# A change to a kernel

A Trainium2 kernel in raw Bass. Each change is traced through the code before it is run; then its result is given, and at the end why.

## The inputs

The reference program's inputs, by name, type and shape:

~~~text
x: float32 [8192, 128]
adj: float32 [8192, 8192]
L0_gnn_W: float32 [128, 128]
L0_gnn_B: float32 [128]
L0_ffn_gate_w: float32 [128, 16]
L0_ffn_gate_b: float32 [16]
L0_ffn_w1: float32 [16, 128, 256]
L0_ffn_b1: float32 [16, 256]
L0_ffn_w2: float32 [16, 256, 128]
L0_ffn_b2: float32 [16, 128]
L0_ffn_gamma: float32 [128]
L0_ffn_beta: float32 [128]
~~~

## The kernel

This version passes the check below.

~~~python
import concourse.bass as bass
from concourse import mybir
from contextlib import ExitStack
F32 = mybir.dt.float32
I32 = mybir.dt.int32
U32 = mybir.dt.uint32
ALU = mybir.AluOpType
ACT = mybir.ActivationFunctionType
AX = mybir.AxisListType
P = 128
EPS = 1e-5
TINY = 1e-18
RSQRT_BITS = 1597463007.0
RSQRT_STEPS = 3
def gnn_moe_kernel(nc, x, adj, gnn_w, gnn_b, gate_w, gate_b, w1, b1, w2, b2, gamma, beta, out):
    N, D = x.shape
    E, _, F = w1.shape
    FT = F // P
    K = 2
    TB = 4
    ROWS = TB * P
    GROUPS = N // ROWS
    JC = 1024
    CHUNKS = N // JC
    RING = 4
    PAIRS = JC // (2 * P)
    PPG = CHUNKS * PAIRS
    WSLOTS = 2
    HALF = TB // 2
    REGION = N + P
    TILES = K * N // P + E
    SPARE = E * REGION
    U = 4
    assert TILES % U == 0
    adj_v = adj.rearrange("(g b p) j -> p g b j", b=TB, p=P)
    out_v = out.rearrange("(g b p) d -> p g b d", b=TB, p=P)
    x_v = x.rearrange("(t p) d -> p t d", p=P)
    rows_in = nc.dram_tensor("rows_in", [SPARE + E * P, D], F32).ap()
    rows_out = nc.dram_tensor("rows_out", [TILES * P, D], F32).ap()
    results_v = rows_out.rearrange("(n u p) d -> p n u d", u=U, p=P)
    ctx = ExitStack()
    with ctx:
        def sb(name, shape, dt=F32):
            return ctx.enter_context(nc.sbuf_tensor(name, shape, dt))
        def sem(name):
            return ctx.enter_context(nc.semaphore(name))
        chunk = sb("chunk", [P, RING, TB, JC])
        wT = sb("wT", [P, WSLOTS, 2 * ROWS])
        msg = sb("msg", [P, N // P, D])
        xs = sb("xs", [P, N // P, D])
        w1s = sb("w1s", [P, E, F])
        w2s = sb("w2s", [P, FT, E, D])
        b1_bc = sb("b1_bc", [P, E, F])
        b2_bc = sb("b2_bc", [P, E, D])
        gws = sb("gws", [P, E])
        wgs = sb("wgs", [P, D])
        bg_bc = sb("bg_bc", [P, D])
        gb_bc = sb("gb_bc", [P, E])
        gamma_bc = sb("gamma_bc", [P, D])
        beta_bc = sb("beta_bc", [P, D])
        ident = sb("ident", [P, P])
        ones = sb("ones", [P, P])
        before = sb("before", [P, P])
        tiny = sb("tiny", [P, 1])
        minus2 = sb("minus2", [P, 1])
        zeros = sb("zeros", [P, D])
        pool_carrier = sb("pool_carrier", [1, 3])
        carrier = sb("carrier", [1, 2])
        iota_e = sb("iota_e", [P, E])
        region0 = sb("region0", [P, E])
        y = sb("y", [P, TB, D])
        yT = sb("yT", [P, ROWS])
        accT = yT
        stats = sb("stats", [P, TB, 6])
        mv = sb("mv", [P, N // P, 2])
        rstd = sb("rstd", [P, N // P])
        var = sb("var", [P, TB])
        nt = sb("nt", [P, TB])
        rs = sb("rs", [P, TB])
        logits = sb("logits", [P, TB, E])
        top8 = sb("top8", [P, TB, 8])
        idx8 = sb("idx8", [P, TB, 8], U32)
        idxf = sb("idxf", [P, TB, K])
        dv = sb("dv", [P, TB])
        ed = sb("ed", [P, TB])
        share = sb("share", [P, N // P, K])
        hot = sb("hot", [P, K, TB, E])
        both = sb("both", [P, TB, E])
        rank = sb("rank", [P, TB, E])
        picked = sb("picked", [P, K, TB, E])
        rowf = sb("rowf", [P, K, TB])
        row_now = sb("row_now", [P, K, TB], I32)
        row_all = sb("row_all", [P, GROUPS, K * TB])
        nexts = sb("nexts", [P, E])
        ends = sb("ends", [1, E], I32)
        count = sb("count", [P, E])
        tiles_of = sb("tiles_of", [P, E])
        tiles_to = [sb(f"tiles_to{i}", [P, E]) for i in range(2)]
        steps128 = sb("steps128", [P, N // P])
        tile_no = sb("tile_no", [1, TILES])
        mv_now = sb("mv_now", [P, TB, 2])
        w_tab = sb("w_tab", [1, TILES], I32)
        r_tab = sb("r_tab", [1, TILES], I32)
        ring = chunk[:, :, :, :].rearrange("p r b j -> p (r b j)")
        rin = ring[:, 0:U * D].rearrange("p (u d) -> p u d", u=U)
        rT = ring[:, 512:512 + U * P].rearrange("p (u d) -> p u d", u=U)
        hs = ring[:, 1024:1024 + U * F].rearrange("p (u f) -> p u f", u=U)
        hT = ring[:, 2048:2048 + U * F].rearrange("p (u f) -> p u f", u=U)
        ro = ring[:, 3072:3072 + U * D].rearrange("p (u d) -> p u d", u=U)
        back = [ring[:, 4096 + i * 1024:5120 + i * 1024].rearrange("p (k d) -> p k d", k=K * TB) for i in range(2)]
        zs = [ring[:, i:i + ROWS].rearrange("p (b d) -> p b d", b=TB) for i in (6144, 8192)]
        fin = [ring[:, 6656 + i * ROWS:6656 + (i + 1) * ROWS].rearrange("p (b d) -> p b d", b=TB) for i in range(2)]
        row_back = [ring[:, 7680 + i * K * TB:7680 + (i + 1) * K * TB].bitcast(I32) for i in range(2)]
        moved = ring[:, 13312:13312 + GROUPS * K * TB * (E - 1)].rearrange("p (r e) -> p r e", e=E - 1)
        move = ring[:, 15360:15360 + GROUPS * K * TB]
        many = ring[0:1, 8192:8192 + TILES * E].rearrange("p (t e) -> p t e", e=E)
        tile_e = ring[0:1, 11264:11264 + TILES]
        tile_s = ring[0:1, 11456:11456 + TILES]
        over = ring[:, 12288:12288 + E * (N // P)].rearrange("p (e k) -> p e k", e=E)
        tp = [ctx.enter_context(nc.psum_tensor(f"tp{i}", [P, 2 * ROWS], F32)) for i in range(2)]
        acc = ctx.enter_context(nc.psum_tensor("acc", [P, ROWS], F32))
        sp_ = [ctx.enter_context(nc.psum_tensor(f"spare{i}", [P, ROWS], F32)) for i in range(2)]
        misc = ctx.enter_context(nc.psum_tensor("misc", [P, ROWS], F32))
        bank_x = [tp[0][:, 0:ROWS], tp[1][:, 0:ROWS], acc[:, :], sp_[0][:, :]]
        bank_y = [tp[0][:, ROWS:2 * ROWS], tp[1][:, ROWS:2 * ROWS], misc[:, :], sp_[1][:, :]]
        loaded = [sem(f"chunk_loaded{i}") for i in range(RING)]
        weights_in = sem("weights_in")
        x_in = sem("x_in")
        masked = sem("masked")
        logged = sem("logged")
        inverted = sem("inverted")
        squared = sem("squared")
        turned = sem("turned")
        weighted = sem("weighted")
        added = sem("added")
        accT_out = sem("accT_out")
        blank = sem("blank")
        zeros_ok = sem("zeros_ok")
        const_ok = sem("const_ok")
        vec = sem("vector_step")
        ln_ready = sem("ln_ready")
        misc_full = sem("misc_full")
        misc_read = sem("misc_read")
        hot_ready = sem("hot_ready")
        diff_ready = sem("diff_ready")
        exp_ready = sem("exp_ready")
        rows_ready = sem("rows_ready")
        carried = sem("carried")
        scattered = sem("scattered")
        y_free = sem("y_free")
        table_ready = sem("table_ready")
        spare_zero = sem("spare_zero")
        padded = sem("padded")
        all_in = sem("all_in")
        rin_full = [sem(f"rin_full{u}") for u in range(U)]
        rin_turned = sem("rin_turned")
        rT_ready = sem("rT_ready")
        hid_full = sem("hid_full")
        hs_ready = sem("hs_ready")
        hid_turned = sem("hid_turned")
        hT_ready = sem("hT_ready")
        o_full = sem("o_full")
        ro_ready = sem("ro_ready")
        ro_out = sem("ro_out")
        ro_free = sem("ro_free")
        idx_ready = sem("idx_ready")
        back_in = [sem(f"back_in{i}") for i in range(2)]
        fin_ready = sem("fin_ready")
        fin_free = sem("fin_free")
        stored = [sem(f"stored{i}") for i in range(2)]
        block = ctx.enter_context(nc.Block())
        W_DMAS = 9
        POOL_CONSTS = 8
        CONSTS = POOL_CONSTS + 2
        MISC = 4
        SETUP_MISC = 2
        def row(t):
            return t.rearrange("(a d) -> a d", a=1).partition_broadcast(P)
        @block.sync
        def _(sp):
            sp.dma_start(xs[:, :, :], x_v).then_inc(x_in, 16)
            def load(g, c):
                sp.dma_start(chunk[:, c % RING, :, :],
                             adj_v[:, g, :, c * JC:(c + 1) * JC]).then_inc(loaded[c % RING], 16)
            sp.dma_start(wgs[:, :], gnn_w).then_inc(x_in, 16)
            sp.dma_start(bg_bc[:, :], row(gnn_b)).then_inc(x_in, 16)
            for c in range(RING):
                load(0, c)
            for dst, src in ((gws[:, :], gate_w),
                             (gb_bc[:, :], row(gate_b)),
                             (w1s[:, :, :], w1.rearrange("e h f -> h e f")),
                             (w2s[:, 0, :, :], w2[:, 0:P, :].rearrange("e f h -> f e h")),
                             (w2s[:, 1, :, :], w2[:, P:2 * P, :].rearrange("e f h -> f e h")),
                             (b1_bc[:, :, :].rearrange("p e f -> p (e f)"), row(b1.rearrange("e f -> (e f)"))),
                             (b2_bc[:, :, :].rearrange("p e d -> p (e d)"), row(b2.rearrange("e d -> (e d)"))),
                             (gamma_bc[:, :], row(gamma)),
                             (beta_bc[:, :], row(beta))):
                sp.dma_start(dst, src).then_inc(weights_in, 16)
            def group(g, last):
                for c in range(CHUNKS):
                    if last and c + RING >= CHUNKS:
                        break
                    sp.wait_ge(turned, (g * CHUNKS + c + 1) * PAIRS)
                    n = c + RING
                    load(g + n // CHUNKS, n % CHUNKS)
            with sp.Fori(0, GROUPS - 1) as g:
                group(g, False)
            group(GROUPS - 1, True)
            sp.wait_ge(table_ready, 1)
            sp.wait_ge(all_in, 1)
            with sp.Fori(0, TILES // U) as n:
                for u in range(U):
                    r = sp.value_load(r_tab[0:1, bass.ds(n * U + u, 1)], min_val=0, max_val=SPARE + (E - 1) * P)
                    sp.wait_ge(rin_turned, n * U + u + 1)
                    sp.dma_start(rin[:, u, :], rows_in[bass.ds(r, P), :]).then_inc(rin_full[u], 16)
            sp.sem_inc(fin_free, 2)
            with sp.Fori(0, GROUPS // 2) as n:
                for i in range(2):
                    sp.wait_ge(fin_ready, 2 * n + i + 1)
                    sp.dma_start(out_v[:, 2 * n + i, :, :], fin[i]).then_inc(stored[i], 16)
                for i in range(2):
                    sp.wait_ge(stored[i], (n + 1) * 16)
                    sp.sem_inc(fin_free, 1)
            for i in range(2):
                sp.wait_ge(stored[i], GROUPS // 2 * 16)
        @block.gpsimd
        def _(pool):
            pool.memset(ident[:, :], 0.0).then_inc(blank, 1)
            pool.memset(before[:, :], 1.0).then_inc(blank, 1)
            pool.memset(ones[:, :], 1.0).then_inc(const_ok, 1)
            pool.memset(tiny[:, :], TINY).then_inc(const_ok, 1)
            pool.memset(zeros[:, :], 0.0).then_inc(zeros_ok, 1)
            pool.memset(pool_carrier[:, :], 0.0).then_inc(zeros_ok, 1)
            pool.iota(iota_e[:, :], pattern=[[1, E]], base=0, channel_multiplier=0,
                      allow_small_or_imprecise_dtypes=True).then_inc(const_ok, 1)
            pool.iota(region0[:, :], pattern=[[REGION, E]], base=0, channel_multiplier=0,
                      allow_small_or_imprecise_dtypes=True).then_inc(const_ok, 1)
            pool.iota(steps128[:, :], pattern=[[P, N // P]], base=0, channel_multiplier=0,
                      allow_small_or_imprecise_dtypes=True).then_inc(const_ok, 1)
            pool.iota(tile_no[:, :], pattern=[[1, TILES]], base=0, channel_multiplier=0,
                      allow_small_or_imprecise_dtypes=True).then_inc(const_ok, 1)
            pool.wait_ge(blank, 2)
            pool.affine_select(out=ident[:, :], in_=ident[:, :], compare_op=ALU.not_equal, fill=1.0,
                               base=0, pattern=[[-1, P]], channel_multiplier=1).then_inc(const_ok, 1)
            pool.affine_select(out=before[:, :], in_=before[:, :], compare_op=ALU.is_gt, fill=0.0,
                               base=0, pattern=[[1, P]], channel_multiplier=-1).then_inc(const_ok, 1)
            pool.wait_ge(zeros_ok, 2)
            for e in range(E):
                pool.dma_start(rows_in[SPARE + e * P:SPARE + (e + 1) * P, :], zeros[:, :]).then_inc(spare_zero, 16)
            def carry():
                pool.tensor_tensor(pool_carrier[0:1, 0:1], pool_carrier[0:1, 1:2], pool_carrier[0:1, 2:3],
                                   ALU.mult).then_inc(carried, 1)
            pool.sem_inc(y_free, 1)
            pool.sem_inc(carried, 1)
            with pool.Fori(0, GROUPS) as g:
                pool.wait_ge(carried, g + 1)
                pool.wait_ge(rows_ready, g + 1)
                carry()
                for k in range(K):
                    for b in range(TB):
                        pool.indirect_dma_start(
                            rows_in, bass.IndirectOffsetOnAxis(row_now[:, k, b:b + 1].bitcast(U32), 0),
                            y[:, b, :], None).then_inc(scattered, 16)
                pool.wait_ge(scattered, (g + 1) * K * TB * 16)
                pool.sem_inc(y_free, 1)
            pool.wait_ge(table_ready, 1)
            with pool.Fori(0, E) as e:
                end = pool.value_load(ends[0:1, bass.ds(e, 1)], min_val=0, max_val=SPARE - P)
                pool.dma_start(rows_in[bass.ds(end, P), :], zeros[:, :]).then_inc(padded, 16)
            pool.wait_ge(padded, E * 16)
            pool.wait_ge(spare_zero, E * 16)
            pool.sem_inc(all_in, 1)
            pool.sem_inc(ro_free, 1)
            with pool.Fori(0, TILES // U) as n:
                pool.wait_ge(ro_ready, (n + 1) * U)
                pool.dma_start(results_v[:, bass.ds(n, 1), :, :].rearrange("p a u d -> p (a u) d"),
                               ro).then_inc(ro_out, 16)
                pool.wait_ge(ro_out, (n + 1) * 16)
                pool.sem_inc(ro_free, 1)
            with pool.Fori(0, GROUPS // 2) as n:
                for i in range(2):
                    pool.wait_ge(carried, GROUPS + 2 * n + i + 1)
                    pool.wait_ge(idx_ready, 2 * n + i + 1)
                    carry()
                    for kb in range(K * TB):
                        pool.indirect_dma_start(
                            back[i][:, kb, :], None, rows_out,
                            bass.IndirectOffsetOnAxis(row_back[i][:, kb:kb + 1].bitcast(U32), 0)).then_inc(back_in[i], 16)
        @block.scalar
        def _(act):
            act.preload_act_table_set("natural_log_exp_and_others")
            act.sem_inc(weighted, 2)
            act.wait_ge(const_ok, CONSTS)
            def half(c, hb):
                return chunk[:, c % RING, hb * HALF:(hb + 1) * HALF, :]
            def log_half(g, c, hb):
                act.wait_ge(masked, (g * CHUNKS + c) * 2 + hb + 1)
                act.activation(half(c, hb), half(c, hb), ACT.Ln, bias=tiny[:, 0:1]).then_inc(logged, 1)
            def invert_half(g, c, hb):
                act.wait_ge(logged, (g * CHUNKS + c) * 2 + hb + 1)
                act.activation(half(c, hb), half(c, hb), ACT.Exp, scale=-1.0).then_inc(inverted, 1)
            def weigh(g, m):
                act.wait_ge(turned, g * PPG + m + 1)
                act.wait_ge(added, g * PPG + m + 1)
                act.activation(wT[:, m % WSLOTS, :], tp[m % 2][:, :], ACT.Exp, bias=minus2[:, 0:1],
                               scale=-2.0).then_inc(weighted, 1)
            def soften(g):
                act.wait_ge(diff_ready, g + 1)
                act.activation(ed[:, :], dv[:, :], ACT.Exp).then_inc(exp_ready, 1)
            def group(g, gate, last):
                for m in range(PPG):
                    c, k = divmod(m, PAIRS)
                    weigh(g, m)
                    n = c + 2
                    if not (last and n >= CHUNKS):
                        (log_half if k < 2 else invert_half)(g + n // CHUNKS, n % CHUNKS, k % 2)
                    if gate and m == 9:
                        soften(g - 1)
            for c in range(2):
                for hb in range(2):
                    log_half(0, c, hb)
                for hb in range(2):
                    invert_half(0, c, hb)
            group(0, False, False)
            with act.Fori(1, GROUPS - 1) as g:
                group(g, True, False)
            group(GROUPS - 1, True, True)
            soften(GROUPS - 1)
            with act.Fori(0, TILES // U) as n:
                for u in range(U):
                    act.wait_ge(rin_turned, U + n * U + u + 1)
                    act.activation(rT[:, u, :], bank_x[u][:, 0:P], ACT.Copy).then_inc(rT_ready, 1)
                for u in range(U):
                    act.wait_ge(hid_turned, n * U + u + 1)
                    act.activation(hT[:, u, :], bank_x[u][:, P:P + F], ACT.Relu).then_inc(hT_ready, 1)
        @block.vector
        def _(dve):
            steps = [0]
            def plain_next():
                dve.tensor_copy(carrier[0:1, 1:2], carrier[0:1, 0:1])
            def link(ins, base, plain=False):
                steps[0] += 1
                ins.then_inc(vec, 1)
                dve.wait_ge(vec, base + steps[0])
                if plain:
                    plain_next()
            def half(c, hb):
                return chunk[:, c % RING, hb * HALF:(hb + 1) * HALF, :]
            def mask_half(g, c, hb):
                if hb == 0:
                    dve.wait_ge(loaded[c % RING], (g * (CHUNKS // RING) + c // RING + 1) * 16)
                dve.scalar_tensor_tensor(out=half(c, hb), in0=half(c, hb), scalar=1.0, in1=half(c, hb),
                                         op0=ALU.is_lt, op1=ALU.mult).then_inc(masked, 1)
            def square_half(g, c, hb):
                dve.wait_ge(inverted, (g * CHUNKS + c) * 2 + hb + 1)
                dve.scalar_tensor_tensor(out=half(c, hb), in0=half(c, hb), scalar=2.0, in1=half(c, hb),
                                         op0=ALU.subtract, op1=ALU.mult).then_inc(squared, 1)
            def rows_norm(src, dst, base, last_inc=None):
                plain_next()
                for b in range(TB):
                    ins = dve.bn_stats(stats[:, b, :], src[:, b, :])
                link(ins, base, plain=True)
                for b in range(TB):
                    ins = dve.bn_aggr(mv_now[:, b, :], stats[:, b, :])
                link(ins, base)
                link(dve.tensor_scalar(var[:, :], mv_now[:, :, 1], EPS, None, ALU.add), base)
                link(dve.tensor_scalar(rs[:, :].bitcast(I32), var[:, :].bitcast(I32), -0.5, RSQRT_BITS,
                                       ALU.mult, ALU.add), base)
                for _ in range(RSQRT_STEPS):
                    link(dve.tensor_tensor(nt[:, :], rs[:, :], rs[:, :], ALU.mult), base)
                    link(dve.tensor_tensor(nt[:, :], nt[:, :], var[:, :], ALU.mult), base)
                    link(dve.tensor_scalar(nt[:, :], nt[:, :], -0.5, 1.5, ALU.mult, ALU.add), base)
                    link(dve.tensor_tensor(rs[:, :], rs[:, :], nt[:, :], ALU.mult), base)
                ins = normalise(src, dst, mv_now, rs)
                if last_inc is None:
                    link(ins, base)
                else:
                    ins.then_inc(last_inc, 1)
            def normalise(src, dst, mvs, rss):
                for b in range(TB):
                    ins = dve.tensor_scalar(dst[:, b, :], src[:, b, :], mvs[:, b, 0:1], rss[:, b:b + 1],
                                            ALU.subtract, ALU.mult)
                return ins
            def blocks(t, g):
                return t[:, bass.ds(g * TB, TB), :] if len(t.shape) == 3 else t[:, bass.ds(g * TB, TB)]
            dve.memset(minus2[:, :], -2.0).then_inc(const_ok, 1)
            dve.memset(carrier[:, :], 0.0).then_inc(const_ok, 1)
            dve.wait_ge(const_ok, CONSTS)
            for hb in range(2):
                mask_half(0, 0, hb)
            dve.sem_inc(misc_read, 1)
            dve.wait_ge(x_in, 3 * 16)
            NORM_STEPS = 4 + 4 * RSQRT_STEPS
            with dve.Fori(0, GROUPS) as g:
                base = g * NORM_STEPS
                steps[0] = 0
                rows_norm(blocks(xs, g), y, base, ln_ready)
                dve.wait_ge(misc_full, g * SETUP_MISC + 1)
                dve.tensor_copy(yT[:, :], misc[:, :]).then_inc(misc_read, 1)
                dve.wait_ge(misc_full, g * SETUP_MISC + 2)
                dve.tensor_tensor(blocks(msg, g), misc[:, :].rearrange("p (b d) -> p b d", b=TB),
                                  bg_bc[:, :].unsqueeze(1).to_broadcast([P, TB, D]), ALU.add).then_inc(misc_read, 1)
            for c in range(1, 3):
                for hb in range(2):
                    mask_half(0, c, hb)
            for hb in range(2):
                square_half(0, 0, hb)
            dve.wait_ge(weights_in, W_DMAS * 16)
            SETUP_ALL = GROUPS * NORM_STEPS
            GATE_STEPS = 10
            dve.tensor_copy(nexts[:, :], region0[:, :]).then_inc(vec, 1)
            dve.wait_ge(vec, SETUP_ALL + 1)
            def spread(t, shape):
                return t.to_broadcast(shape)
            def gate_sum(g):
                dve.wait_ge(added, (g + 1) * PPG + WSLOTS)
                dve.tensor_copy(accT[:, :], acc[:, :]).then_inc(accT_out, 1)
            def gate_base(g):
                return SETUP_ALL + 1 + g * (NORM_STEPS + GATE_STEPS)
            def gate_rows(g):
                base = gate_base(g)
                steps[0] = 0
                dve.wait_ge(misc_full, SETUP_MISC * GROUPS + g * MISC + 1)
                dve.tensor_tensor(blocks(xs, g), misc[:, :].rearrange("p (b d) -> p b d", b=TB),
                                  blocks(xs, g), ALU.add).then_inc(misc_read, 1)
                dve.wait_ge(misc_read, 1 + SETUP_MISC * GROUPS + g * MISC + 1)
                dve.wait_ge(y_free, g + 1)
                rows_norm(blocks(xs, g), y, base, ln_ready)
                dve.tensor_copy(blocks(mv, g), mv_now[:, :, :])
                dve.tensor_copy(blocks(rstd, g), rs[:, :])
            def gate_turn(g):
                dve.wait_ge(misc_full, SETUP_MISC * GROUPS + g * MISC + 2)
                dve.tensor_copy(yT[:, :], misc[:, :]).then_inc(misc_read, 1)
            def gate_choose(g):
                base = gate_base(g)
                results = SETUP_MISC * GROUPS + g * MISC
                dve.wait_ge(misc_full, results + 3)
                dve.tensor_tensor(logits[:, :, :], misc[:, 0:TB * E].rearrange("p (b e) -> p b e", b=TB),
                                  gb_bc[:, :].unsqueeze(1).to_broadcast([P, TB, E]), ALU.add).then_inc(misc_read, 1)
                dve.wait_ge(misc_read, 1 + results + 3)
                plain_next()
                for b in range(TB):
                    ins = dve.max(top8[:, b, :], logits[:, b, :])
                link(ins, base, plain=True)
                for b in range(TB):
                    ins = dve.max_index(idx8[:, b, :], top8[:, b, :], logits[:, b, :])
                link(ins, base)
                dve.tensor_tensor(dv[:, :], top8[:, :, 1], top8[:, :, 0], ALU.subtract).then_inc(diff_ready, 1)
                link(dve.tensor_copy(idxf[:, :, :], idx8[:, :, 0:K]), base)
                for k in range(K):
                    ins = dve.tensor_tensor(hot[:, k, :, :], iota_e[:, :].unsqueeze(1).to_broadcast([P, TB, E]),
                                            idxf[:, :, k:k + 1].to_broadcast([P, TB, E]), ALU.is_equal)
                link(ins, base)
                dve.tensor_tensor(both[:, :, :], hot[:, 0, :, :], hot[:, 1, :, :], ALU.add).then_inc(hot_ready, 1)
            def gate_place(g):
                base = gate_base(g)
                dve.wait_ge(misc_full, SETUP_MISC * GROUPS + g * MISC + 4)
                dve.tensor_tensor(rank[:, :, :], misc[:, 0:TB * E].rearrange("p (b e) -> p b e", b=TB),
                                  nexts[:, :].unsqueeze(1).to_broadcast([P, TB, E]), ALU.add).then_inc(vec, 1)
                steps[0] += 1
                dve.wait_ge(vec, base + steps[0])
                dve.tensor_tensor(nexts[:, :], misc[:, TB * E:(TB + 1) * E], nexts[:, :], ALU.add).then_inc(misc_read, 1)
                link(dve.tensor_tensor(picked[:, :, :, :], hot[:, :, :, :],
                                       rank[:, :, :].unsqueeze(1).to_broadcast([P, K, TB, E]), ALU.mult), base)
                link(dve.reduce_sum(rowf[:, :, :], picked[:, :, :, :], AX.X), base)
                dve.tensor_copy(row_all[:, bass.ds(g, 1), :].rearrange("p a k -> p (a k)"),
                                rowf[:, :, :].rearrange("p k b -> p (k b)"))
                dve.tensor_copy(row_now[:, :, :], rowf[:, :, :]).then_inc(rows_ready, 1)
                dve.wait_ge(exp_ready, g + 1)
                link(dve.tensor_scalar(dv[:, :], ed[:, :], 1.0, None, ALU.add), base)
                link(dve.reciprocal(dv[:, :], dv[:, :]), base)
                mine = blocks(share, g)
                dve.tensor_copy(mine[:, :, 0], dv[:, :])
                link(dve.tensor_tensor(mine[:, :, 1], ed[:, :], dv[:, :], ALU.mult), base)
            def group(g, gate, last):
                if gate:
                    gate_sum(g - 1)
                for m in range(PPG):
                    c, k = divmod(m, PAIRS)
                    n = c + (1 if k < 2 else 3)
                    if not (last and n >= CHUNKS):
                        (square_half if k < 2 else mask_half)(g + n // CHUNKS, n % CHUNKS, k % 2)
                    if gate and m == 2:
                        gate_rows(g - 1)
                    if gate and m == 5:
                        gate_turn(g - 1)
                    if gate and m == 7:
                        gate_choose(g - 1)
                    if gate and m == 11:
                        gate_place(g - 1)
                        assert steps[0] == NORM_STEPS + GATE_STEPS
            group(0, False, False)
            with dve.Fori(1, GROUPS - 1) as g:
                group(g, True, False)
            group(GROUPS - 1, True, True)
            g = GROUPS - 1
            gate_sum(g)
            gate_rows(g)
            gate_turn(g)
            gate_choose(g)
            gate_place(g)
            base = gate_base(GROUPS)
            steps[0] = 0
            link(dve.tensor_copy(ends[:, :], nexts[0:1, :]), base)
            link(dve.tensor_tensor(count[:, :], nexts[:, :], region0[:, :], ALU.subtract), base)
            NB = N // P
            link(dve.tensor_tensor(over, count[:, :].unsqueeze(2).to_broadcast([P, E, NB]),
                                   steps128[:, :].unsqueeze(1).to_broadcast([P, E, NB]), ALU.is_gt), base)
            link(dve.reduce_sum(tiles_of[:, :], over, AX.X), base)
            upto, step = tiles_of, 1
            while step < E:
                to = tiles_to[0] if upto is not tiles_to[0] else tiles_to[1]
                dve.tensor_copy(to[:, 0:step], upto[:, 0:step])
                link(dve.tensor_tensor(to[:, step:E], upto[:, step:E], upto[:, 0:E - step], ALU.add), base)
                upto, step = to, 2 * step
            link(dve.tensor_tensor(many, upto[0:1, :].unsqueeze(1).to_broadcast([1, TILES, E]),
                                   tile_no[:, :].unsqueeze(2).to_broadcast([1, TILES, E]), ALU.is_le), base)
            link(dve.reduce_sum(tile_e, many, AX.X), base)
            link(dve.tensor_tensor(many, many, tiles_of[0:1, :].unsqueeze(1).to_broadcast([1, TILES, E]), ALU.mult), base)
            link(dve.reduce_sum(tile_s, many, AX.X), base)
            link(dve.tensor_tensor(tile_s, tile_no[:, :], tile_s, ALU.subtract), base)
            link(dve.tensor_scalar(w_tab[:, :], tile_e, float(E - 1), None, ALU.min), base)
            link(dve.tensor_scalar(tile_e, tile_e, float(REGION), None, ALU.mult), base)
            dve.scalar_tensor_tensor(out=r_tab[:, :], in0=tile_s, scalar=float(P), in1=tile_e,
                                     op0=ALU.mult, op1=ALU.add).then_inc(table_ready, 1)
            dve.wait_ge(table_ready, 1)
            link(dve.tensor_scalar(tiles_of[:, :], tiles_of[:, :], float(P), -float(REGION), ALU.mult, ALU.add), base)
            rows_flat = row_all[:, :, :].rearrange("p g k -> p (g k)")
            wide = [P, GROUPS * K * TB, E - 1]
            link(dve.tensor_tensor(moved, rows_flat.unsqueeze(2).to_broadcast(wide),
                                   region0[:, 1:E].unsqueeze(1).to_broadcast(wide), ALU.is_ge), base)
            link(dve.tensor_tensor(moved, moved, tiles_of[:, 0:E - 1].unsqueeze(1).to_broadcast(wide), ALU.mult), base)
            link(dve.reduce_sum(move, moved, AX.X), base)
            link(dve.tensor_tensor(rows_flat, rows_flat, move, ALU.add), base)
            with dve.Fori(0, TILES // U) as n:
                for u in range(U):
                    e = dve.value_load(w_tab[0:1, bass.ds(n * U + u, 1)], min_val=0, max_val=E - 1)
                    dve.wait_ge(hid_full, n * U + u + 1)
                    dve.tensor_tensor(hs[:, u, :], bank_y[u][:, P:P + F],
                                      b1_bc[:, bass.ds(e, 1), :].rearrange("p a f -> p (a f)"), ALU.add).then_inc(hs_ready, 1)
                for u in range(U):
                    e = dve.value_load(w_tab[0:1, bass.ds(n * U + u, 1)], min_val=0, max_val=E - 1)
                    dve.wait_ge(o_full, n * U + u + 1)
                    if u == 0:
                        dve.wait_ge(ro_free, n + 1)
                    dve.tensor_tensor(ro[:, u, :], bank_y[u][:, 0:D],
                                      b2_bc[:, bass.ds(e, 1), :].rearrange("p a d -> p (a d)"), ALU.add).then_inc(ro_ready, 1)
            dve.wait_ge(ro_free, TILES // U + 1)
            for i in range(2):
                dve.tensor_copy(row_back[i], row_all[:, i, :]).then_inc(idx_ready, 1)
            LIST_STEPS = steps[0]
            LAST_STEPS = NORM_STEPS + 6
            def last_stage(g, i, n, more):
                lbase = base + LIST_STEPS + g * LAST_STEPS
                steps[0] = 0
                z = zs[i]
                link(normalise(blocks(xs, g), z, blocks(mv, g), blocks(rstd, g)), lbase)
                dve.wait_ge(back_in[i], (n + 1) * K * TB * 16)
                mine = blocks(share, g)
                for k in range(K):
                    for b in range(TB):
                        ins = dve.scalar_tensor_tensor(out=z[:, b, :], in0=back[i][:, k * TB + b, :],
                                                       scalar=mine[:, b, k:k + 1], in1=z[:, b, :],
                                                       op0=ALU.mult, op1=ALU.add)
                    link(ins, lbase)
                if more:
                    dve.tensor_copy(row_back[i], row_all[:, bass.ds(g + 2, 1), :].rearrange("p a k -> p (a k)")).then_inc(idx_ready, 1)
                rows_norm(z, z, lbase)
                link(dve.tensor_tensor(z, z, gamma_bc[:, :].unsqueeze(1).to_broadcast([P, TB, D]), ALU.mult), lbase)
                link(dve.tensor_tensor(z, z, beta_bc[:, :].unsqueeze(1).to_broadcast([P, TB, D]), ALU.add), lbase)
                assert steps[0] == LAST_STEPS
                dve.wait_ge(fin_free, g + 1)
                dve.tensor_tensor(fin[i], z, blocks(xs, g), ALU.add).then_inc(fin_ready, 1)
            with dve.Fori(0, GROUPS // 2 - 1) as n:
                for i in range(2):
                    last_stage(2 * n + i, i, n, True)
            for i in range(2):
                last_stage(GROUPS - 2 + i, i, GROUPS // 2 - 1, False)
        @block.tensor
        def _(pe):
            pe.sem_inc(added, WSLOTS)
            pe.wait_ge(const_ok, CONSTS)
            pe.wait_ge(x_in, 3 * 16)
            def turn_rows():
                for b in range(TB):
                    ins = pe.transpose(misc[:, b * P:(b + 1) * P], y[:, b, :], ident[:, :])
                ins.then_inc(misc_full, 1)
            with pe.Fori(0, GROUPS) as g:
                pe.wait_ge(ln_ready, g + 1)
                turn_rows()
                pe.wait_ge(misc_read, 1 + g * SETUP_MISC + 1)
                for b in range(TB):
                    ins = pe.matmul(misc[:, b * D:(b + 1) * D], yT[:, b * P:(b + 1) * P], wgs[:, :],
                                    start=True, stop=True)
                ins.then_inc(misc_full, 1)
                pe.wait_ge(misc_read, 1 + g * SETUP_MISC + 2)
            def gate_sum(g):
                pe.wait_ge(misc_read, 1 + SETUP_MISC * GROUPS + g * MISC)
                for b in range(TB):
                    ins = pe.transpose(misc[:, b * P:(b + 1) * P], accT[:, b * P:(b + 1) * P], ident[:, :])
                ins.then_inc(misc_full, 1)
            def gate_turn(g):
                pe.wait_ge(ln_ready, GROUPS + g + 1)
                turn_rows()
            def gate_logits(g):
                pe.wait_ge(misc_read, 1 + SETUP_MISC * GROUPS + g * MISC + 2)
                for b in range(TB):
                    ins = pe.matmul(misc[:, b * E:(b + 1) * E], yT[:, b * P:(b + 1) * P], gws[:, :],
                                    start=True, stop=True)
                ins.then_inc(misc_full, 1)
            def gate_ranks(g):
                pe.wait_ge(hot_ready, g + 1)
                flat = both[:, :, :].rearrange("p b e -> p (b e)")
                pe.matmul(misc[:, 0:TB * E], before[:, :], flat, start=True, stop=False, skip_group_check=True)
                for d in range(1, TB):
                    pe.matmul(misc[:, d * E:TB * E], ones[:, :], flat[:, 0:(TB - d) * E], start=False,
                              stop=(d == TB - 1), skip_group_check=True)
                for b in range(TB):
                    ins = pe.matmul(misc[:, TB * E:(TB + 1) * E], ones[:, :], flat[:, b * E:(b + 1) * E],
                                    start=(b == 0), stop=(b == TB - 1), skip_group_check=True)
                ins.then_inc(misc_full, 1)
            def group(g, gate, last):
                def products(m):
                    pe.wait_ge(weighted, g * PPG + m + 1 + 2)
                    if gate and m == 0:
                        pe.wait_ge(accT_out, g)
                    for k in range(2):
                        n = 2 * m + k
                        ins = pe.matmul(acc[:, :], msg[:, n, :], wT[:, m % WSLOTS, k * ROWS:(k + 1) * ROWS],
                                        start=(n == 0), stop=(n == 2 * PPG - 1))
                    ins.then_inc(added, 1)
                for m in range(PPG):
                    c, k = divmod(m, PAIRS)
                    if k == 0:
                        pe.wait_ge(squared, (g * CHUNKS + c + 1) * 2)
                    pe.wait_ge(weighted, g * PPG + m + 1)
                    for t in range(2):
                        for b in range(TB):
                            j = (2 * k + t) * P
                            ins = pe.transpose(tp[m % 2][:, t * ROWS + b * P:t * ROWS + (b + 1) * P],
                                               chunk[:, c % RING, b, j:j + P], ident[:, :])
                    ins.then_inc(turned, 1)
                    if m:
                        products(m - 1)
                    if gate and m == 1:
                        gate_sum(g - 1)
                    if gate and m == 4:
                        gate_turn(g - 1)
                    if gate and m == 6:
                        gate_logits(g - 1)
                    if gate and m == 10:
                        gate_ranks(g - 1)
                products(PPG - 1)
            pe.wait_ge(weights_in, W_DMAS * 16)
            group(0, False, False)
            with pe.Fori(1, GROUPS - 1) as g:
                group(g, True, False)
            g = GROUPS - 1
            group(g, True, True)
            pe.wait_ge(accT_out, GROUPS)
            gate_sum(g)
            gate_turn(g)
            gate_logits(g)
            gate_ranks(g)
            pe.sem_inc(rin_turned, U)
            pe.wait_ge(misc_read, 1 + SETUP_MISC * GROUPS + GROUPS * MISC)
            pe.wait_ge(table_ready, 1)
            with pe.Fori(0, TILES // U) as n:
                for u in range(U):
                    pe.wait_ge(rin_full[u], (n + 1) * 16)
                    pe.transpose(bank_x[u][:, 0:P], rin[:, u, :], ident[:, :]).then_inc(rin_turned, 1)
                for u in range(U):
                    e = pe.value_load(w_tab[0:1, bass.ds(n * U + u, 1)], min_val=0, max_val=E - 1)
                    pe.wait_ge(rT_ready, n * U + u + 1)
                    pe.matmul(bank_y[u][:, P:P + F], rT[:, u, :],
                              w1s[:, bass.ds(e, 1), :].rearrange("p a f -> p (a f)"),
                              start=True, stop=True).then_inc(hid_full, 1)
                for u in range(U):
                    pe.wait_ge(hs_ready, n * U + u + 1)
                    for t in range(FT):
                        ins = pe.transpose(bank_x[u][:, P + t * P:P + (t + 1) * P], hs[:, u, t * P:(t + 1) * P],
                                           ident[:, :])
                    ins.then_inc(hid_turned, 1)
                for u in range(U):
                    e = pe.value_load(w_tab[0:1, bass.ds(n * U + u, 1)], min_val=0, max_val=E - 1)
                    pe.wait_ge(hT_ready, n * U + u + 1)
                    for t in range(FT):
                        ins = pe.matmul(bank_y[u][:, 0:D], hT[:, u, t * P:(t + 1) * P],
                                        w2s[:, t, bass.ds(e, 1), :].rearrange("p a d -> p (a d)"),
                                        start=(t == 0), stop=(t == FT - 1))
                    ins.then_inc(o_full, 1)
                pe.wait_ge(ro_ready, (n + 1) * U)
_INS = ['x', 'adj', 'L0_gnn_W', 'L0_gnn_B', 'L0_ffn_gate_w', 'L0_ffn_gate_b', 'L0_ffn_w1', 'L0_ffn_b1',
        'L0_ffn_w2', 'L0_ffn_b2', 'L0_ffn_gamma', 'L0_ffn_beta']
_OUTS = [((8192, 128), 'float32')]
def kernel(**inputs):
    import numpy as _np
    import concourse.bacc as _bacc
    from concourse import mybir as _mybir
    from concourse.bass_utils import run_bass_kernel_spmd as _run
    nc = _bacc.Bacc("TRN2", target_bir_lowering=False, num_devices=1)
    arrays, args = {}, []
    for name in _INS:
        a = _np.ascontiguousarray(inputs[name])
        arrays[f"in_{name}_dram"] = a
        args.append(nc.dram_tensor(f"in_{name}_dram", a.shape, _mybir.dt.from_np(a.dtype), kind="ExternalInput").ap())
    for i, (shape, dtype) in enumerate(_OUTS):
        dt = _mybir.dt.from_np(_np.dtype(dtype))
        args.append(nc.dram_tensor(f"out_{i}_dram", shape, dt, kind="ExternalOutput").ap())
    gnn_moe_kernel(nc, *args)
    r = _run(nc, [arrays], core_ids=[0])
    got = tuple(r.results[0][f"out_{i}_dram"] for i in range(len(_OUTS)))
    return got[0]
~~~

## The check

Each version is built for the chip and then run in the instruction-level simulator with its race detector on. The run must end, and the outputs must be finite and agree with the reference within bounds. A version can fail by a data race, a semaphore race, a deadlock, NaN or inf, wrong values, a read of memory that it has not written, or a refusal by the build. The simulator fills memory that was never written with NaN and refuses most reads of bytes that still belong to an earlier tile. The race detector takes semaphore waits and drains, with what follows from them, as order. Queue order serves between TensorE's matmuls and transposes, except in the row-tile case below; on another engine it does not order a compute instruction's write after an earlier compute instruction's read, whatever the distance. It also counts as data races, when nothing orders them, two engines on one PSUM bank and 32-partition quadrant, reads included; two matmuls from different row tiles of one tiling mode into one bank and quadrant; and two Pool instructions in which different Q7 cores both read or both write the same 16 partitions, the cores being counted from each operand's start partition. A wait on an engine's compute instruction covers its earlier compute instructions. Most reads of SBUF or PSUM bytes last written under another tensor's name are refused, padding included.

## Change 1, to the kernel above

~~~diff
--- before.py
+++ after.py
@@ -35,9 +35,11 @@
     adj_v = adj.rearrange("(g b p) j -> p g b j", b=TB, p=P)
     out_v = out.rearrange("(g b p) d -> p g b d", b=TB, p=P)
     x_v = x.rearrange("(t p) d -> p t d", p=P)
+    H = U // 2
+    TURNS = TILES // U
     rows_in = nc.dram_tensor("rows_in", [SPARE + E * P, D], F32).ap()
     rows_out = nc.dram_tensor("rows_out", [TILES * P, D], F32).ap()
-    results_v = rows_out.rearrange("(n u p) d -> p n u d", u=U, p=P)
+    results_v = rows_out.rearrange("(n u p) d -> p n u d", u=H, p=P)
     ctx = ExitStack()
     with ctx:
         def sb(name, shape, dt=F32):
@@ -161,7 +163,7 @@
         hT_ready = sem("hT_ready")
         o_full = sem("o_full")
         ro_ready = sem("ro_ready")
-        ro_out = sem("ro_out")
+        ro_out = [sem(f"ro_out{h}") for h in range(2)]
         ro_free = sem("ro_free")
         idx_ready = sem("idx_ready")
         back_in = [sem(f"back_in{i}") for i in range(2)]
@@ -270,13 +272,14 @@
             pool.wait_ge(padded, E * 16)
             pool.wait_ge(spare_zero, E * 16)
             pool.sem_inc(all_in, 1)
-            pool.sem_inc(ro_free, 1)
-            with pool.Fori(0, TILES // U) as n:
-                pool.wait_ge(ro_ready, (n + 1) * U)
-                pool.dma_start(results_v[:, bass.ds(n, 1), :, :].rearrange("p a u d -> p (a u) d"),
-                               ro).then_inc(ro_out, 16)
-                pool.wait_ge(ro_out, (n + 1) * 16)
-                pool.sem_inc(ro_free, 1)
+            pool.sem_inc(ro_free, 2)
+            with pool.Fori(0, TURNS) as n:
+                for h in range(2):
+                    pool.wait_ge(ro_ready, n * U + (h + 1) * H)
+                    pool.dma_start(results_v[:, bass.ds(2 * n + h, 1), :, :].rearrange("p a u d -> p (a u) d"),
+                                   ro[:, h * H:(h + 1) * H, :]).then_inc(ro_out[h], 16)
+                    pool.wait_ge(ro_out[h], (n + 1) * 16)
+                    pool.sem_inc(ro_free, 1)
             with pool.Fori(0, GROUPS // 2) as n:
                 for i in range(2):
                     pool.wait_ge(carried, GROUPS + 2 * n + i + 1)
@@ -326,13 +329,26 @@
                 group(g, True, False)
             group(GROUPS - 1, True, True)
             soften(GROUPS - 1)
-            with act.Fori(0, TILES // U) as n:
-                for u in range(U):
-                    act.wait_ge(rin_turned, U + n * U + u + 1)
+            def copy_rows(n, h):
+                for i in range(H):
+                    u = (h % 2) * H + i
+                    act.wait_ge(rin_turned, U + n * U + h * H + i + 1)
                     act.activation(rT[:, u, :], bank_x[u][:, 0:P], ACT.Copy).then_inc(rT_ready, 1)
-                for u in range(U):
-                    act.wait_ge(hid_turned, n * U + u + 1)
+            def relu_hidden(n, h):
+                for i in range(H):
+                    u = (h % 2) * H + i
+                    act.wait_ge(hid_turned, n * U + h * H + i + 1)
                     act.activation(hT[:, u, :], bank_x[u][:, P:P + F], ACT.Relu).then_inc(hT_ready, 1)
+            def step(n, last):
+                copy_rows(n, 1)
+                relu_hidden(n, 0)
+                if not last:
+                    copy_rows(n, 2)
+                relu_hidden(n, 1)
+            copy_rows(0, 0)
+            with act.Fori(0, TURNS - 1) as n:
+                step(n, False)
+            step(TURNS - 1, True)
         @block.vector
         def _(dve):
             steps = [0]
@@ -391,15 +407,21 @@
             dve.sem_inc(misc_read, 1)
             dve.wait_ge(x_in, 3 * 16)
             NORM_STEPS = 4 + 4 * RSQRT_STEPS
-            with dve.Fori(0, GROUPS) as g:
-                base = g * NORM_STEPS
+            def norm_group(g):
                 steps[0] = 0
-                rows_norm(blocks(xs, g), y, base, ln_ready)
+                rows_norm(blocks(xs, g), y, g * NORM_STEPS, ln_ready)
+            def keep_group(g, more):
                 dve.wait_ge(misc_full, g * SETUP_MISC + 1)
                 dve.tensor_copy(yT[:, :], misc[:, :]).then_inc(misc_read, 1)
+                if more:
+                    norm_group(g + 1)
                 dve.wait_ge(misc_full, g * SETUP_MISC + 2)
                 dve.tensor_tensor(blocks(msg, g), misc[:, :].rearrange("p (b d) -> p b d", b=TB),
                                   bg_bc[:, :].unsqueeze(1).to_broadcast([P, TB, D]), ALU.add).then_inc(misc_read, 1)
+            norm_group(0)
+            with dve.Fori(0, GROUPS - 1) as g:
+                keep_group(g, True)
+            keep_group(GROUPS - 1, False)
             for c in range(1, 3):
                 for hb in range(2):
                     mask_half(0, c, hb)
@@ -532,20 +554,35 @@
             link(dve.tensor_tensor(moved, moved, tiles_of[:, 0:E - 1].unsqueeze(1).to_broadcast(wide), ALU.mult), base)
             link(dve.reduce_sum(move, moved, AX.X), base)
             link(dve.tensor_tensor(rows_flat, rows_flat, move, ALU.add), base)
-            with dve.Fori(0, TILES // U) as n:
-                for u in range(U):
-                    e = dve.value_load(w_tab[0:1, bass.ds(n * U + u, 1)], min_val=0, max_val=E - 1)
-                    dve.wait_ge(hid_full, n * U + u + 1)
+            def expert_of(n, h, i):
+                return dve.value_load(w_tab[0:1, bass.ds(n * U + h * H + i, 1)], min_val=0, max_val=E - 1)
+            def bias_hidden(n, h):
+                for i in range(H):
+                    u = (h % 2) * H + i
+                    e = expert_of(n, h, i)
+                    dve.wait_ge(hid_full, n * U + h * H + i + 1)
                     dve.tensor_tensor(hs[:, u, :], bank_y[u][:, P:P + F],
                                       b1_bc[:, bass.ds(e, 1), :].rearrange("p a f -> p (a f)"), ALU.add).then_inc(hs_ready, 1)
-                for u in range(U):
-                    e = dve.value_load(w_tab[0:1, bass.ds(n * U + u, 1)], min_val=0, max_val=E - 1)
-                    dve.wait_ge(o_full, n * U + u + 1)
-                    if u == 0:
-                        dve.wait_ge(ro_free, n + 1)
+            def bias_output(n, h):
+                for i in range(H):
+                    u = (h % 2) * H + i
+                    e = expert_of(n, h, i)
+                    dve.wait_ge(o_full, n * U + h * H + i + 1)
+                    if i == 0:
+                        dve.wait_ge(ro_free, 2 * n + h + 1)
                     dve.tensor_tensor(ro[:, u, :], bank_y[u][:, 0:D],
                                       b2_bc[:, bass.ds(e, 1), :].rearrange("p a d -> p (a d)"), ALU.add).then_inc(ro_ready, 1)
-            dve.wait_ge(ro_free, TILES // U + 1)
+            def step(n, first):
+                bias_hidden(n, 0)
+                if not first:
+                    bias_output(n, -1)
+                bias_hidden(n, 1)
+                bias_output(n, 0)
+            step(0, True)
+            with dve.Fori(1, TURNS) as n:
+                step(n, False)
+            bias_output(TURNS, -1)
+            dve.wait_ge(ro_free, 2 * TURNS + 2)
             for i in range(2):
                 dve.tensor_copy(row_back[i], row_all[:, i, :]).then_inc(idx_ready, 1)
             LIST_STEPS = steps[0]
@@ -665,31 +702,59 @@
             pe.sem_inc(rin_turned, U)
             pe.wait_ge(misc_read, 1 + SETUP_MISC * GROUPS + GROUPS * MISC)
             pe.wait_ge(table_ready, 1)
-            with pe.Fori(0, TILES // U) as n:
-                for u in range(U):
-                    pe.wait_ge(rin_full[u], (n + 1) * 16)
+            def expert_of(n, h, i):
+                return pe.value_load(w_tab[0:1, bass.ds(n * U + h * H + i, 1)], min_val=0, max_val=E - 1)
+            def turn_tile(n, h):
+                for i in range(H):
+                    u = (h % 2) * H + i
+                    pe.wait_ge(rin_full[u], (n + 1 + h // 2) * 16)
                     pe.transpose(bank_x[u][:, 0:P], rin[:, u, :], ident[:, :]).then_inc(rin_turned, 1)
-                for u in range(U):
-                    e = pe.value_load(w_tab[0:1, bass.ds(n * U + u, 1)], min_val=0, max_val=E - 1)
-                    pe.wait_ge(rT_ready, n * U + u + 1)
+            def hidden(n, h):
+                for i in range(H):
+                    u = (h % 2) * H + i
+                    e = expert_of(n, h, i)
+                    pe.wait_ge(rT_ready, n * U + h * H + i + 1)
                     pe.matmul(bank_y[u][:, P:P + F], rT[:, u, :],
                               w1s[:, bass.ds(e, 1), :].rearrange("p a f -> p (a f)"),
                               start=True, stop=True).then_inc(hid_full, 1)
-                for u in range(U):
-                    pe.wait_ge(hs_ready, n * U + u + 1)
+            def turn_hidden(n, h):
+                for i in range(H):
+                    u = (h % 2) * H + i
+                    pe.wait_ge(hs_ready, n * U + h * H + i + 1)
                     for t in range(FT):
                         ins = pe.transpose(bank_x[u][:, P + t * P:P + (t + 1) * P], hs[:, u, t * P:(t + 1) * P],
                                            ident[:, :])
                     ins.then_inc(hid_turned, 1)
-                for u in range(U):
-                    e = pe.value_load(w_tab[0:1, bass.ds(n * U + u, 1)], min_val=0, max_val=E - 1)
-                    pe.wait_ge(hT_ready, n * U + u + 1)
+            def output(n, h, first=False):
+                for i in range(H):
+                    u = (h % 2) * H + i
+                    e = expert_of(n, h, i)
+                    if i == 0 and not first:
+                        pe.wait_ge(ro_ready, n * U + h * H + H - U)
+                    pe.wait_ge(hT_ready, n * U + h * H + i + 1)
                     for t in range(FT):
                         ins = pe.matmul(bank_y[u][:, 0:D], hT[:, u, t * P:(t + 1) * P],
                                         w2s[:, t, bass.ds(e, 1), :].rearrange("p a d -> p (a d)"),
                                         start=(t == 0), stop=(t == FT - 1))
                     ins.then_inc(o_full, 1)
-                pe.wait_ge(ro_ready, (n + 1) * U)
+            def step(n, kind):
+                hidden(n, 0)
+                turn_tile(n, 1)
+                if kind != "first":
+                    output(n, -1, kind == "second")
+                turn_hidden(n, 0)
+                hidden(n, 1)
+                if kind != "last":
+                    turn_tile(n, 2)
+                output(n, 0, kind == "first")
+                turn_hidden(n, 1)
+            turn_tile(0, 0)
+            step(0, "first")
+            step(1, "second")
+            with pe.Fori(2, TURNS - 1) as n:
+                step(n, "middle")
+            step(TURNS - 1, "last")
+            output(TURNS, -1)
 _INS = ['x', 'adj', 'L0_gnn_W', 'L0_gnn_B', 'L0_ffn_gate_w', 'L0_ffn_gate_b', 'L0_ffn_w1', 'L0_ffn_b1',
         'L0_ffn_w2', 'L0_ffn_b2', 'L0_ffn_gamma', 'L0_ffn_beta']
 _OUTS = [((8192, 128), 'float32')]
~~~

### Trace

1. Hunks in order.
- New `H = U // 2` = 2 and `TURNS = TILES // U`. `results_v` is now viewed with u=H, so n counts half-turns.
- `ro_out` becomes two semaphores.
- Pool: `ro_free` starts at 2. Each half of `ro` (2 tiles) gets its own store, wait and increment.
- ACT: `rT`/`hT` work is split into `copy_rows` and `relu_hidden` per half, skewed.
- DVE setup: `norm_group(g + 1)` moves between the `yT` copy and the `msg` add. It touches `y`, `mv_now`, `rs`, `stats`, `vec` and `ln_ready`.
- DVE expert phase: `bias_hidden` and `bias_output` per half, skewed, on `hs`, `ro` and `bank_y`.
- PE expert phase: `turn_tile`, `hidden`, `turn_hidden` and `output` per half, on `bank_x` and `bank_y`. The closing `pe.wait_ge(ro_ready, (n + 1) * U)` is removed.

2. Setup on DVE: does writing `y` for group 1 overtake PE's transposes of group 0? Before `norm_group(1)`, DVE passes `misc_full` >= 1, which the last transpose of `turn_rows` increments, so those reads of `y` are done. The write of `mv_now` after the read by `normalise` is ordered by the same wait, because PE had waited on `ln_ready` >= 1. `yT` for g=1 is written after `misc_full` >= 2, that is, after the g=0 matmuls. PE rewrites `misc` only after `misc_read` >= 2 (matmuls) and >= 3 (next transposes).

3. Setup counts: each `rows_norm` with `ln_ready` links 1+1+1+1+12 = 16 = `NORM_STEPS`. The bases are 0, 16, and so on up to 15*16. `norm_group(0)` plus loop trips 0..14 cover groups 0..15, and `keep_group(15, False)` closes. `SETUP_ALL` still agrees.

4. Store side. Call the half q = 2n+h. `bias_output(q)` waits for `ro_free` >= q+1. The value starts at 2 and gains 1 per finished store, so q=2 needs 3, which means store 0 is finished. The final wait 2*TURNS+2 means all halves are stored. Pool waits `ro_ready` >= 2q+2, and `ro_out[h]` >= (n+1)*16 is met only by its own store. With u=H, `results_v` places tile 2q+i at row block 2q+i, as before. `ro` and its view keep two dimensions plus d on both sides. This part holds.

5. The orders with q as the half number:
- PE: turn(0), then for each q: hidden(q), turn(q+1), output(q-1), turn_hidden(q).
- ACT: copy(0), then for each q: copy(q+1), relu(q).
- DVE: bias_hidden(q), then bias_output(q-1).

Deadlock? hidden(0) needs copy(0), which needs turn(0). bias_hidden(0) lets turn_hidden(0) go. copy(1) needs turn(1), which is issued before turn_hidden(0). relu(0) and bias_hidden(1) follow. output(0) needs relu(0), with its `ro_ready` wait skipped by `first`. output(2), in `step(1, "second")`, waits for 4+0+2-4 = 2, the first two outputs, which bias_output(0) supplies after bias_hidden(1). At a middle q, output(q-1) waits for 2q-4, supplied by bias_output(q-3), which needs nothing later from PE. The tail `output(TURNS, -1)` reads table index TILES-2+i, in range. No cycle is found.

6. Input side. `turn_tile(n, 2)` waits for `rin_full[u]` >= (n+2)*16, with u=0,1. SP's second load of slot 0 waits for `rin_turned` >= 5, that is, the initial 4 plus the first transpose. The order of tiles on PE (0,1,2,3,4,5, ...) equals SP's order, so counts match buffers. The last step skips turn(2*TURNS), and ACT's last step skips the matching copy.

7. Banks. `bank_x[0]` is `tp[0][:, 0:512]`, 2048 bytes, one bank. turn writes columns 0:128 and turn_hidden writes 128:384 of it. ACT reads 0:128 in `copy_rows` and 128:384 in `relu_hidden`. `bank_y[0]` is the next bank, with output at 0:128 and hidden at 128:384. PE and the reader therefore share a bank even where columns differ, and the Trainium skill's PSUM page says such accesses collide on bank and quadrant whatever the columns.

8. Is turn(2) on PE ordered after relu(0) on ACT? Step 0 on PE runs turn_hidden(0), hidden(1), turn(2), output(0).
- turn_hidden(0) increments `hid_turned` to 1 and 2, releasing `act.activation(hT[:, u, :], bank_x[u][:, P:P + F], ACT.Relu)` for u=0,1.
- hidden(1) waits for `rT_ready` >= 3 and 4, given by copy(1). ACT issues copy(1) before relu(0), so that wait covers only copy(0) and copy(1).
- turn(2) then waits for `rin_full[0]` >= 32, whose producer depends on `rin_turned` 5 only, as in step 6.
- The wait that would cover relu(0), `pe.wait_ge(hT_ready, ...)`, stands in output(0), after turn(2).

So `pe.transpose(bank_x[u][:, 0:P], ...)` for u=0 and ACT's read of `bank_x[0]` have no chain between them. Both start soon after turn_hidden(0), so real overlap is also plausible. The old loop had PE pass all `hT_ready` waits of a turn before the next turn's transposes.

9. A middle trip, q=6: hidden(6) waits for `rT_ready` up to copy(6). turn(7) writes banks of u=2,3 (`acc`, `sp_[0]`). relu(5) reads those banks and sits after copy(6) on ACT. The newest `hT_ready` wait before turn(7) is that of output(4), which covers relu(4). The hazard repeats every half.

10. `bank_y`: is hidden(2) ordered after bias_output(0)? PE has passed `hs_ready` >= 4 in turn_hidden(1), which covers bias_hidden(1). DVE issues bias_output(0) after that. hidden(2) waits for `rT_ready` >= 5, from ACT, which waited on PE alone. The `ro_ready` >= 2 wait is in output(2), two blocks later. Thus the matmul into `bank_y[0][:, P:P+F]` and DVE's read of `bank_y[0][:, 0:D]` are unordered too.

11. Remaining SBUF buffers. `rT` for q+2 is copied after turn(q+2), which PE issues after hidden(q+1), so hidden(q) has read it, and `rin_turned` covers that in order. `hs(q+2)` waits for `hid_full` of q+2, behind turn_hidden(q) on PE. `hT(q+2)` waits for `hid_turned` of q+2, behind output(q). These close.

12. Build side: the compute operands keep their shapes. `step` on DVE is rebound from an integer only after the while loop is over. Nothing here is refused on the printed lines.

13. Ranking: the waits cannot hang, the setup part is ordered, and values come out right if timing is kind. The first fault met would be the turn(2) against relu(0) conflict on bank `tp[0][:, 0:512]`, unordered on any schedule, then hidden(2) against bias_output(0). The forecast is a data race of the PSUM bank kind.

Verdict before the run: it fails with a data race (chance of passing: 4 in 100).

### Result

The version failed with a data race.

~~~text
PsumBankConflict: PSUM bank conflict (core 0): PE WRITE(tp0) and the earlier Activation READ(tp0) both use PSUM bank 0, partitions 0-31, and nothing orders them: the earlier instruction is Activation instruction #1045 and engine PE is only synchronized with Activation instructions through #1044.
Prior Instruction I-1172 : ACT Activation wait:S[hid_turned]>=R[Activation_tmp_1169] out=[dt.float32@chunk_set+2048:[[16384, 128], [1, 256]]] in=[dt.float32@tp0_set+128:[[1024, 128], [1, 256]], 0, 1, 0] func=ActivationFunctionType.Relu  update:S[hT_ready]++1
Current Instruction I-4524 :  PE Matmult wait:S[rin_full0]>=32 out=[dt.float32@tp0_set:[[1024, 128], [1, 128]]] in=[dt.float32@ident_set:[[128, 128], [1, 128]], dt.float32@chunk_set:[[16384, 128], [1, 128]]] start_tensor_calc=True stop_tensor_calc=True is_transpose=True tile_size=(128, 128) tile_position=(0, 0)  update:S[rin_turned]++1
~~~

## Trying a fix

Steps 8 and 10 found it. I-4524, waiting on `rin_full0` >= 32, is turn(2); #1045 is relu(0) for u=0, reading `tp0` at 128; #1044 ends copy(1). A repair orders relu(q-1) before turn(q+1), and bias_output(q-2) before hidden(q), for every half.

~~~diff
--- before.py
+++ after.py
@@ -739,13 +739,17 @@
                     ins.then_inc(o_full, 1)
             def step(n, kind):
+                if kind != "first":
+                    pe.wait_ge(ro_ready, n * U - H)
                 hidden(n, 0)
-                turn_tile(n, 1)
                 if kind != "first":
                     output(n, -1, kind == "second")
+                turn_tile(n, 1)
                 turn_hidden(n, 0)
+                if kind != "first":
+                    pe.wait_ge(ro_ready, n * U)
                 hidden(n, 1)
+                output(n, 0, kind == "first")
                 if kind != "last":
                     turn_tile(n, 2)
-                output(n, 0, kind == "first")
                 turn_hidden(n, 1)
             turn_tile(0, 0)
~~~

output(q-1) now precedes turn(q+1), so its `hT_ready` waits cover relu(q-1). hidden(q) waits for `ro_ready` >= 2q-2, which covers bias_output(q-2). The risk is a deadlock, but relu(q-1) needs only copy(q) and turn_hidden(q-1), and bias_output(q-2) needs bias_hidden(q-1) and output(q-2), all issued earlier. The SBUF buffers keep their order. A fault hidden behind the first remains possible but unlikely. Chance of passing: 90 in 100.

The patched version passed the check.

The run confirms order for both bank pairs in the simulator; the patched version was not run on a chip. It cures the fault and gives up issuing turn(q+1) ahead of output(q-1). The `ro_ready` waits still standing in `output` are now redundant. The forecast's list for bias_output(q-2) omits `ro_free`, which Pool raises after stores that need nothing later from PE. The two added `ro_ready` waits were not tested apart from the moved `output` calls.

## Why change 1 failed

The message names the shared bank, and the Trainium skill's PSUM page gives the rule: TensorE writing and ScalarE reading one bank and quadrant collide even at disjoint columns, and colliding reads mostly return wrong data. A run on a chip would go wrong when the two overlap (not run).

Before the change, PE passed all U `hT_ready` waits, then `ro_ready`, before the next trip's transposes.

The trace in hindsight. Step 8 decided it and names the reported pair, on the bank found in step 7.

Step 10 has one false count: "The `ro_ready` >= 2 wait is in output(2), two blocks later." After hidden(2) come turn(3), output(1), turn_hidden(2), hidden(3), turn(4), then output(2), so it is the sixth block. The fault named there stands on the code, though the failing run stopped earlier. The patched version does not have it: `step` waits for `ro_ready` >= 1*4-2 = 2 before hidden(2).

The `ro_free`, `rin_full` and setup counts recompute as written. No step rests on left-out lines. The later pass supports steps 2 to 4, 6 and 11 in the simulator. Step 5's PE order was changed by the patch and `ro_ready` waits were added, so the pass does not test that step as traced; its counts recompute as written on the printed code.

To carry over. When a loop over PSUM banks is reordered, take each TensorE write into a bank and quadrant and find the wait that orders it after every other engine's latest read or write of any column there; a wait that covers only the instruction before that access does not.
